# A change to a kernel

A Trainium2 kernel in Tile for eight cores. Each change is traced through the code before it is run; then its result is given, and at the end why.

## The inputs

From the reference program:

~~~python
kernel_name = 'mk_macaron_d1_jaxref_r4_55c593'
_drawn_inputs = setup_float32
def setup_float32(seed: int=0):
    np.random.seed(seed)
    _w = jnp.asarray
    def _L0_attn_setup():
        import jax, jax.numpy as jnp
        import numpy as np
        B, L, D = (4, 512, 512)
        E, N, DT, DC = (1024, 16, 128, 4)
        EPS = 1e-05
        key = jax.random.key(0)
        ks = jax.random.split(key, 12)
        s = lambda k, shape, scale: jax.random.normal(k, shape, jnp.float32) * scale
        return {'x': jax.random.normal(ks[0], (B, L, D), jnp.float32), 'norm_w': jnp.ones((D,), jnp.float32), 'W_skip': s(ks[1], (E, D), 0.02), 'W_in': s(ks[2], (E, D), 0.02), 'conv_w': s(ks[3], (E, 1, DC), 0.1), 'conv_b': jnp.zeros((E,), jnp.float32), 'Wd1': s(ks[4], (DT, E), 0.02), 'Wd2': s(ks[5], (E, DT), 0.02), 'bd2': jnp.zeros((E,), jnp.float32), 'WB': s(ks[6], (N, E), 0.02), 'WC': s(ks[7], (N, E), 0.02), 'A_log': s(ks[8], (E, N), 0.5), 'W_D': jnp.ones((E,), jnp.float32), 'W_out': s(ks[9], (D, E), 0.02)}
    _L0_attn_in = _L0_attn_setup()
    def _L0_ffn_setup():
        import jax, jax.numpy as jnp
        import numpy as np
        def _sparsify_2to4(h):
            B, S, I = h.shape
            g = h.reshape(B, S, I // 4, 4)
            a = jnp.abs(g)
            _, idx = jax.lax.top_k(a, 2)
            pos = jnp.arange(4)
            mask = (pos == idx[..., 0:1]) | (pos == idx[..., 1:2])
            return (g * mask.astype(g.dtype)).reshape(B, S, I)
        key = jax.random.key(0)
        k1, k2, k3, k4 = jax.random.split(key, 4)
        B, S, H, I = (4, 512, 512, 2048)
        x = jax.random.normal(k1, (B, S, H), dtype=jnp.float32)
        w_gate = jax.random.normal(k2, (H, I), dtype=jnp.float32) / np.sqrt(H)
        w_up = jax.random.normal(k3, (H, I), dtype=jnp.float32) / np.sqrt(H)
        w_down = jax.random.normal(k4, (I, H), dtype=jnp.float32) / np.sqrt(I)
        return {'x': x, 'w_gate': w_gate, 'w_up': w_up, 'w_down': w_down}
    _L0_ffn_in = _L0_ffn_setup()
    _d = {'L0_attn_x': _L0_attn_in['x'], 'L0_attn_norm_w': _L0_attn_in['norm_w'], 'L0_attn_W_skip': _L0_attn_in['W_skip'], 'L0_attn_W_in': _L0_attn_in['W_in'], 'L0_attn_conv_w': _L0_attn_in['conv_w'], 'L0_attn_conv_b': _L0_attn_in['conv_b'], 'L0_attn_Wd1': _L0_attn_in['Wd1'], 'L0_attn_Wd2': _L0_attn_in['Wd2'], 'L0_attn_bd2': _L0_attn_in['bd2'], 'L0_attn_WB': _L0_attn_in['WB'], 'L0_attn_WC': _L0_attn_in['WC'], 'L0_attn_A_log': _L0_attn_in['A_log'], 'L0_attn_W_D': _L0_attn_in['W_D'], 'L0_attn_W_out': _L0_attn_in['W_out'], 'L0_ffn_w_gate': _L0_ffn_in['w_gate'], 'L0_ffn_w_up': _L0_ffn_in['w_up'], 'L0_ffn_w_down': _L0_ffn_in['w_down']}
    _x0 = _d['L0_attn_x']
    _d['L0_attn_x'] = jax.random.normal(jax.random.fold_in(jax.random.key(0), 1), (8, 512, 512), dtype=_x0.dtype)
    del _x0
    return _d
def setup_float32(seed=0):
    import zlib
    import numpy as np
    out = dict(_drawn_inputs(seed))
    spreads = {'L0_attn_norm_w': (1.0, 0.2),
     'L0_attn_conv_b': (0.0, 0.1),
     'L0_attn_bd2': (0.0, 0.1),
     'L0_attn_W_D': (1.0, 0.2)}
    factors = {}
    for name, (base, spread) in spreads.items():
        noise = np.random.default_rng([zlib.crc32(name.encode()), seed]).standard_normal(out[name].shape)
        drawn = base * np.exp(spread * noise) if base else spread * noise
        out[name] = jnp.asarray(drawn.astype(out[name].dtype))
    for name, factor in factors.items():
        out[name] = (out[name] * factor).astype(out[name].dtype)
    return out
def setup_inputs():
    return {k: jnp.asarray(v).astype(jnp.bfloat16) for k, v in setup_float32(0).items()}
~~~

## The kernel

This version passes the check below. Parts that the changes do not touch are left out, as marked.

~~~python
import contextlib
import concourse.bass as bass
import concourse.tile as tile
from concourse import mybir
A = mybir.AluOpType
F = mybir.ActivationFunctionType
BF = mybir.dt.bfloat16
F32 = mybir.dt.float32
F16 = mybir.dt.float16
U16 = mybir.dt.uint16
ENG = mybir.EngineType
P = 128
L, D, I, E, N, DT = 512, 512, 2048, 1024, 16, 128
H = L // 2
ET = E // P
HS = 16.0
EPS = 1e-5
NG = 4
S = H + 2
RESET = 1e25
def input_shard_spec():
    return {"L0_attn_x": (("core_a", "core_b", "hbm"), None, None)}
def kernel(tc, ins, outs):
# ... lines 24 to 26 left out
    with (
# ... lines 28 to 32 left out
        tc.tile_pool(name="scr", bufs=1, space=bass.MemoryType.DRAM) as dp,
        tc.manual_schedule(engines={ENG.PE, ENG.Activation, ENG.DVE, ENG.Pool, ENG.SP}),
    ):
        ep0 = early.enter_context(tc.sbuf_pool(name="early0", bufs=1, side="right", reuse_waits="tile"))
        x_sb = ep0.tile([P, 4, D], BF, name="x_sb")
# ... lines 38 to 40 left out
        negA = cp.tile([P, ET, N], F32, name="negA")
        alog = cp.tile([P, ET, N], BF, name="alog")
        with nc.allow_non_contiguous_dma(reason="small parameter"):
            nc.scalar.dma_start(out=alog[:], in_=ins["L0_attn_A_log"].rearrange("(t p) n -> p t n", p=P))
        tiny = cp.tile([P, 4], F32, name="tiny")
# ... lines 46 to 48 left out
        ident = cp.tile([P, P], BF, name="ident")
# ... lines 50 to 54 left out
        mhalf = cp.tile([P, 1], F32, name="mhalf")
        nc.gpsimd.memset(mhalf[:], -0.5)
        ones16 = cp.tile([N, P], BF, name="ones16")
        nc.gpsimd.memset(ones16[:], 1.0)
        wg = [(wp if g < 3 else ep0).tile([P, 4, 512], BF, name=f"wg{g}") for g in range(4)]
        wu = [(wp if g < 3 else ep0).tile([P, 4, 512], BF, name=f"wu{g}") for g in range(4)]
        wd = ep0.tile([P, 4, 4, D], BF, name="wd")
# ... lines 62 to 67 left out
        def params(name, shape, src):
            raw = cp.tile([P, *shape], BF, name=name + "_r")
            with nc.allow_non_contiguous_dma(reason="small parameter"):
                nc.sync.dma_start(out=raw[:], in_=src)
            t = cp.tile([P, *shape], F32, name=name)
            praw[name] = (t, raw)
            return t
# ... lines 75 to 82 left out
        WskT = ep0.tile([P, 4, E], BF, name="WskT")
        xT2 = ep0.tile([P, 4, L], BF, name="xT2")
        ep = early.enter_context(tc.sbuf_pool(name="early", bufs=1, side="right", reuse_waits="tile"))
        WinT = ep.tile([P, 4, E], BF, name="WinT")
        dgc = ep.tile([P, ET, 4, P], BF, name="dgc")
        WoT = wp.tile([P, ET, D], BF, name="WoT")
        Wd1T = ep.tile([P, ET, DT], BF, name="Wd1T")
        Wd2T = ep.tile([P, E], BF, name="Wd2T")
        WBCT = ep.tile([P, ET + 3, 2 * N], BF, name="WBCT")
        dgD = wp.tile([P, ET, P], BF, name="dgD")
        nc.gpsimd.memset(WBCT[:, ET:, :], 0.0)
        for k in range(4):
            nc.sync.dma_start_transpose(out=WinT[:, k, :], in_=ins["L0_attn_W_in"][:, k * P : (k + 1) * P])
        for k in range(4):
            nc.sync.dma_start_transpose(out=WskT[:, k, :], in_=ins["L0_attn_W_skip"][:, k * P : (k + 1) * P])
        for t in range(ET):
            cs = slice(t * P, (t + 1) * P)
            nc.sync.dma_start_transpose(out=WBCT[:, t, 0:N], in_=ins["L0_attn_WB"][:, cs])
            nc.sync.dma_start_transpose(out=WBCT[:, t, N:], in_=ins["L0_attn_WC"][:, cs])
            nc.sync.dma_start_transpose(out=Wd1T[:, t, :], in_=ins["L0_attn_Wd1"][:, cs])
        nc.sync.dma_start_transpose(out=Wd2T[:], in_=ins["L0_attn_Wd2"][:, :])
        for t in range(ET):
            nc.sync.dma_start_transpose(out=WoT[:, t, :], in_=ins["L0_attn_W_out"][:, t * P : (t + 1) * P])
        x1 = rp.tile([P, 4, D], F32, name="x1")
        PT = {}
        for i in range(2):
            PT[6 + i] = pp.tile([P, 512], F32, name=f"B{i}")
        def wides(pool, pre, n):
            for i in range(n):
                PT[f"w{i}"] = pool.tile([P, 4, H], F32, name=f"{pre}w{i}")
        def banks(pool, pre, ids):
            for i in ids:
                PT[i] = pool.tile([P, 512], F32, name=f"{pre}b{i}")
        def wide(i):
            return PT[f"w{i}"][:]
        def bank(i):
            return PT[i][:]
        def ln_stats(src, sp, m, eps, tiles=None):
            if tiles:
                mv, r, ve, st = tiles
            else:
                mv = sp.tile([P, 2], F32, name="mv", tag="mv", bufs=4)
                r = sp.tile([P, 1], F32, name="r", tag="r", bufs=4)
                ve = sp.tile([P, 1], F32, name="ve", tag="ve", bufs=4)
                st = sp.tile([P, 6], F32, name="st", tag="st", bufs=4)
            nc.vector.bn_stats(st[:, :], src[:, m, :])
            nc.vector.bn_aggr(mv[:, :], st[:, :])
            nc.vector.tensor_scalar(ve[:, :], mv[:, 1:2], eps, None, A.add)
            nc.gpsimd.tensor_tensor(r[:, :], ve[:, :], mhalf[:], op=A.pow)
            return mv, r
        def ln_apply(src, dst, m, mvr):
            mv, r = (t if isinstance(t, bass.AP) else t[:] for t in mvr)
            nc.vector.tensor_scalar(dst[:, m, :], src[:, m, :], mv[:, 0:1], r, A.subtract, A.mult)
        def pe_transpose(xln, b, m, strided):
            pt = bank(b).bitcast(BF)[:, 0 : 4 * P].rearrange("p (k c) -> p k c", k=4)
            for k in range(4):
                src = xln[:, m, k::4] if strided else xln[:, m, k * P : (k + 1) * P]
                nc.tensor.transpose(pt[:, k, :], src, ident[:])
            return pt
        def evac(pt, xT, m):
            nc.vector.tensor_copy(xT[:, :, m * P : (m + 1) * P], pt)
        rot = [0]
        def gu_mm(xT, g, c0, w, o=0):
            pts = []
            for w_ in (wg, wu):
# ... lines 148 to 156 left out
                pts.append(pt)
            return pts
        def gu_post(fp, pts, hs, g, c0, w, fast, direct=False):
            pg, pu = pts
            def tl(name, n, dt):
                return fp.tile([P, n, H], dt, name=name, tag=name, bufs=2)[:, :, 0:w]
# ... lines 163 to 165 left out
            if direct:
                nc.vector.scalar_tensor_tensor(h, pu, 1.0 / HS, s, A.mult, A.mult)
            else:
                uv = tl("uv", 4, F16)
                nc.scalar.activation(uv, pu, F.Copy, scale=1.0 / HS)
                nc.vector.tensor_tensor(h, uv, s, op=A.mult)
            key = tl("key", 4, U16)
            for kk in range(4):
# ... lines 174 to 186 left out
            nc.vector.tensor_tensor(mask, key, ta.to_broadcast([P, 4, w]), op=A.is_ge)
            (nc.vector if fast else nc.gpsimd).tensor_tensor(hs[g][:, :, c0 : c0 + w], h, mask, op=A.mult)
        def gu(fp, xT, hs, g, c0, w, fast=False):
            gu_post(fp, gu_mm(xT, g, c0, w), hs, g, c0, w, fast)
        def down_mm(wd, hs, m, b, gs):
            po = bank(b)
            for g in gs:
                for kk in range(4):
                    nc.tensor.matmul(
                        po, hs[g][:, kk, m * P : (m + 1) * P], wd[:, g, kk, :],
                        start=g == 0 and kk == 0, stop=g == 3 and kk == 3, skip_group_check=True,
                    )
            return po
        ALL = range(4)
        f1ps = contextlib.ExitStack()
        with tc.sbuf_pool(name="f1", bufs=1, reuse_waits="tile") as fp:
            p6 = f1ps.enter_context(tc.psum_pool(name="psf1", bufs=1, reuse_waits="tile"))
            wides(p6, "f", 3)
            warm = fp.tile([P, 512], BF, name="warm")
# ... lines 206 to 208 left out
            xln = fp.tile([P, 4, D], BF, name="xln")
            xT = fp.tile([P, 4, L], BF, name="xT")
            hs = [fp.tile([P, 4, L], F16, name=f"hs{g}") for g in range(4)]
            def ln_half(hf):
                ms = (2 * hf, 2 * hf + 1)
                mvs = [ln_stats(x_sb, fp, m, EPS) for m in ms]
                for m, mvr in zip(ms, mvs):
                    ln_apply(x_sb, xln, m, mvr)
            def tr_half(hf):
                for m in (2 * hf, 2 * hf + 1):
                    evac(pe_transpose(xln, 6 + (m + 1) % 2, m, True), xT, m)
# ... lines 220 to 223 left out
            tr_half(1)
            nc.vector.tensor_scalar(negA[:], negA[:], -1.0, -1e-22, A.mult, A.min)
            def mk_dgc(t):
                nc.gpsimd.tensor_tensor(
                    dgc[:, t], ident[:].unsqueeze(1).to_broadcast([P, 4, P]),
                    praw["convw"][1][:, t, :].unsqueeze(2).to_broadcast([P, 4, P]), op=A.mult,
                )
            for g in ALL:
                pts = gu_mm(xT, g, 0, H) if g else pts0
                if g == 2:
                    for t, raw in praw.values():
                        nc.gpsimd.tensor_copy(t[:], raw[:])
                    nc.gpsimd.tensor_scalar(normw[:], normw[:], (1.0 + EPS) ** -0.5, None, A.mult)
                if g >= 2:
                    for t in range(2 * (g - 2), 2 * (g - 1)):
                        mk_dgc(t)
                gu_post(fp, pts, hs, g, 0, H, False)
            for g in ALL:
                pts = gu_mm(xT, g, H, H)
                if g < 3:
                    for t in range(4 + g, 5 + g if g < 2 else 8):
                        mk_dgc(t)
                for W in (WinT, WskT):
                    nc.vector.tensor_scalar(W[:, g, :], W[:, g, :], normw[:, g : g + 1], None, A.mult)
                gu_post(fp, pts, hs, g, H, H, g == 3)
            xln2 = fp.tile([P, 4, D], BF, name="xln2")
            E2 = EPS * EPS / (1.0 + EPS)
            def evac_x1(m, po):
                nc.vector.scalar_tensor_tensor(x1[:, m, :], po, 0.5 * HS, x_sb[:, m, :], A.mult, A.add)
            po = [None] * 4
            po[0] = down_mm(wd, hs, 0, 6, ALL)
            evac_x1(0, po[0])
# ... lines 256 to 263 left out
            def ubank(t):
                return bank(0 if t == 4 else 2 + t % 4)
            def proj(t, cs):
                for k in range(4):
                    nc.tensor.matmul(
                        ubank(t)[:, cs], WinT[:, k, t * P : (t + 1) * P], xT2[:, k, cs],
                        start=k == 0, stop=k == 3, skip_group_check=True,
                    )
# ... lines 272 to 282 left out
            mv3 = ln_stats(x1, fp, 3, E2)
            ln_apply(x1, xln2, 3, mv3)
            for t in range(4):
                proj(t, slice(0, 3 * P))
            pt3 = pe_transpose(xln2, 7, 3, False)
            proj(4, slice(0, 3 * P))
            evac(pt3, xT2, 3)
            for t in range(4):
                proj(t, slice(3 * P, L))
            nc.gpsimd.tensor_tensor(
                dgD[:], ident[:].unsqueeze(1).to_broadcast([P, ET, P]),
                praw["wD"][1][:].unsqueeze(2).to_broadcast([P, ET, P]), op=A.mult,
            )
        with tc.sbuf_pool(name="mam", bufs=1, reuse_waits="tile") as mp:
            u = mp.tile([P, ET, L], BF, name="u")
            gt = mp.tile([P, ET, L], BF, name="gt")
            dgB = mp.tile([P, 2, N, P], BF, name="dgB")
            dgC = mp.tile([P, 2, 2, N, P], BF, name="dgC")
            dgE = mp.tile([P, 2, N - NG, P], BF, name="dgE")
            Bbc = mp.tile([P, NG, H], BF, name="Bbc")
            Cbc = mp.tile([P, NG, 2, H], BF, name="Cbc")
            cbb = mp.tile([P, H], BF, name="cbb")
            dl = mp.tile([P, ET, 3, S], BF, name="dl")
            du = mp.tile([P, ET, L], BF, name="du")
            bt = mp.tile([P, 6, 2 * N, 2], BF, name="bt")
            nc.gpsimd.memset(dl[:, :, 0, H:], 0.0)
            nc.gpsimd.memset(dl[:, :, 2, 1:2], RESET)
            dut, vt = {}, {}
            C2 = mp.tile([N, H], BF, name="C2")
            cbs = mp.tile([N, H], BF, name="cbs")
            def diags(dst, src, n):
                nc.vector.tensor_tensor(
                    dst.rearrange("p n (c w) -> p n c w", w=2),
                    ident[:].rearrange("p (c w) -> p c w", w=2).unsqueeze(1).to_broadcast([P, n, P // 2, 2]),
                    src.unsqueeze(2).to_broadcast([P, n, P // 2, 2]), op=A.mult,
                )
            def mk_dgB(n0, n):
                for lb in range(2):
                    diags(dgB[:, lb, n0 : n0 + n, :], bt[:, 2 + lb, n0 : n0 + n, :], n)
            def pool_dgC(a_, lb):
                for n0 in range(0, N, NG):
                    nc.gpsimd.tensor_tensor(
                        dgC[:, a_, lb, n0 : n0 + NG, :], ident[:].unsqueeze(1).to_broadcast([P, NG, P]),
                        bt[:, (2 if a_ else 4) + lb, N + n0 : N + n0 + NG, 0:1].to_broadcast([P, NG, P]), op=A.mult,
                    )
            def mk_dgE(lb):
                diags(dgE[:, lb], bt[:, lb, NG:N, :], N - NG)
            def mk_dgC(a_, lb):
                diags(dgC[:, a_, lb], bt[:, (2 if a_ else 4) + lb, N:, :], N)
            def s_tr(t):
                dut[t] = mp.tile([P, 2, P], BF, name="duT", tag="duT", bufs=5)
                nc.sync.dma_start_transpose(out=dut[t][:], in_=du[:, t, H:])
            def s_v(t):
                vt[t] = mp.tile([P, H], BF, name="v", tag="v", bufs=2)
                nc.gpsimd.tensor_tensor(vt[t][:], du[:, t, 0:H], cbb[:], op=A.mult)
            with tc.sbuf_pool(name="m1", bufs=1, reuse_waits="tile") as sp:
                p1 = bank(0)
                pBCw = bank(1)
                pBC = pBCw[0 : 2 * N, :]
                ups = {}
                def conv(t):
                    up = ups[t]
                    last = t == ET - 1
                    pet = (3, 1) if last else (1,) if t >= 5 else ()
                    pc = bank(6 + t % 2).rearrange("p (a k) -> p a k", a=2)
                    taps = [(0, 2, 1, 1), (0, 0, 1, 0), (1, 2, 0, 2), (1, 0, 0, 1)]
                    for c in pet:
                        nc.tensor.matmul(
                            pc, dgc[:, t, c, :], up[:, :, (c + 1) // 2 : (c + 1) // 2 + H],
                            start=c == pet[0], stop=False, skip_group_check=True,
                        )
                    for i, (oh, c, ih, off) in enumerate(taps):
                        nc.tensor.matmul(
                            pc[:, oh, :], dgc[:, t, c, :], up[:, ih, off : off + H],
                            start=i == 0 and not pet, stop=i == len(taps) - 1, skip_group_check=True,
                        )
                    src = pc
                    if not last:
                        src = sp.tile([P, 2, H], F32, name="cu", tag="cu", bufs=2)[:]
                        nc.vector.scalar_tensor_tensor(src, up[:, :, 2:], convw[:, t, 3:4], pc, A.mult, A.add)
                        if not pet:
                            nc.vector.scalar_tensor_tensor(src, up[:, :, 1 : 1 + H], convw[:, t, 1:2], src, A.mult, A.add)
                    nc.scalar.activation(
                        u[:, t, :].rearrange("p (a k) -> p a k", a=2), src, F.Silu, bias=convb[:, t : t + 1]
                    )
                def acc(t):
                    st, sp_ = t == 0, t == ET - 1
                    nc.tensor.matmul(p1, Wd1T[:, t, :], u[:, t, :], start=st, stop=sp_, skip_group_check=True)
                    nc.tensor.matmul(pBCw, WBCT[:, t : t + 4, :].rearrange("p t n -> p (t n)"), u[:, t, :], start=st, stop=sp_, skip_group_check=True)
                def evac_up(t):
                    up = ups[t] = sp.tile([P, 2, H + 2], BF, name="up", tag="up", bufs=5)
                    nc.gpsimd.memset(up[:, :, 0:2], 0.0)
                    nc.scalar.copy(up[:, :, 2:], ubank(t).rearrange("p (a k) -> p a k", a=2))
# ... lines 376 to 388 left out
                BC = sp.tile([2 * N, L], BF, name="BC")
                d1 = sp.tile([P, L], BF, name="d1")
# ... lines 391 to 393 left out
                scr = dp.tile([2 * N, L], BF, name="scr")
                nc.sync.dma_start(out=scr[:], in_=BC[:])
                nc.sync.dma_start(out=C2[:], in_=scr[N:, 0:H])
                def ld_B(dst, n0):
                    nc.sync.dma_start(out=dst, in_=scr[n0 : n0 + NG, 0:H].unsqueeze(0).to_broadcast([P, NG, H]))
                ld_B(Bbc[:], 0)
                def ld_C(dst, n0):
                    for a_, c0 in ((1, H), (0, 1)):
                        nc.sync.dma_start(
                            out=dst[:, :, a_, :],
                            in_=scr[N + n0 : N + n0 + NG, c0 : c0 + H].unsqueeze(0).to_broadcast([P, NG, H]),
                        )
                ld_C(Cbc, N - NG)
                def sbank(t):
                    return 2 + t % 4 if t < 6 else t
                def skip_mm(i):
                    t, k = i // 4, i % 4
                    nc.tensor.matmul(
                        bank(sbank(t)), WskT[:, k, t * P : (t + 1) * P], xT2[:, k, :],
                        start=k == 0, stop=k == 3, skip_group_check=True,
                    )
                    if k == 3 and t < 6:
                        nc.vector.tensor_copy(gt[:, t, :], bank(sbank(t)))
                def dview(t):
                    flat = dl[:, t].rearrange("p a s -> p (a s)")
                    return flat[:, 0 : 2 * (S + 1)].rearrange("p (a s) -> p a s", s=S + 1)[:, :, 0:H]
                def delta(t):
                    pd = bank(6 + t % 2)
                    nc.tensor.matmul(pd, Wd2T[:, t * P : (t + 1) * P], d1[:], start=True, stop=True, skip_group_check=True)
                    nc.scalar.activation(
                        dview(t), pd.rearrange("p (a k) -> p a k", a=2), F.Softplus, bias=bd2[:, t : t + 1]
                    )
                def dsum(t):
                    nc.gpsimd.tensor_tensor(dl[:, t, 2, 2 : H + 1], dl[:, t, 0, 1:H], dl[:, t, 1, 2 : H + 1], op=A.add)
                def dmul(t):
                    (nc.gpsimd if t else nc.vector).tensor_tensor(
                        du[:, t, :].rearrange("p (a k) -> p a k", a=2), dview(t),
                        u[:, t, :].rearrange("p (a k) -> p a k", a=2), op=A.mult,
                    )
                def skips(n):
                    pos[0] = min(4 * ET, pos[0] + n)
                    for i in range(pos[0] - n, pos[0]):
                        skip_mm(i)
                pos = [0]
                skips(3)
                for t in range(ET):
                    delta(t)
                    if t == 0:
                        ptb = bank(1).bitcast(BF)[:, 0 : 12 * N].rearrange("p (a n) -> p a n", a=6)
                        for lb in range(6):
                            c0 = lb * P if lb < 4 else 1 + (lb - 4) * P
                            nc.tensor.transpose(ptb[:, lb, :], BC[:, c0 : c0 + P], ident[0 : 2 * N, 0 : 2 * N])
                        nc.vector.tensor_copy(bt[:], ptb.unsqueeze(3).to_broadcast([P, 6, 2 * N, 2]))
                        dsum(0)
                        dmul(0)
                        s_tr(0)
                    skips(1)
                    if t == 1:
                        mk_dgB(0, 4)
                        mk_dgC(1, 0)
                    if t == 4:
                        nc.vector.tensor_tensor(cbs[:], BC[0:N, 0:H], C2[:], op=A.mult)
                    if 1 <= t < 5:
                        dmul(t)
# ... lines 458 to 466 left out
            with (
                tc.sbuf_pool(name="m3z", bufs=1, side="right", reuse_waits="tile") as zp,
                tc.sbuf_pool(name="m3", bufs=1, side="right", reuse_waits="tile") as sp,
            ):
                pyps = contextlib.ExitStack()
                pyp = pyps.enter_context(tc.psum_pool(name="pspy", bufs=1, reuse_waits="tile"))
                banks(pyp, "y", range(2))
                pbps = contextlib.ExitStack()
                wides(pbps.enter_context(tc.psum_pool(name="pspb", bufs=1, reuse_waits="tile")), "p", 2)
                GPT = N // NG
                G = ET * GPT
                at, bet, qt, pbt_, hwt, hTt, pyt, tht = ({} for _ in range(8))
                def s_exp(g):
                    t, n0 = g // GPT, (g % GPT) * NG
                    a = at[g] = sp.tile([P, 3, NG, H], F16, name="a", tag="a", bufs=5)
                    for j in range(NG):
                        rows = 2 if j >= NG - prod(g) else 3
                        nc.scalar.activation(
                            a[:, 0:rows, j, :], dl[:, t, 0:rows, 1 : H + 1], F.Exp, scale=negA[:, t, n0 + j : n0 + j + 1]
                        )
                def prod(g):
                    return (0, 0, NG, NG // 2)[g % GPT] if g >= GPT else 0
                def rpath(g):
                    return g >= GPT and g % GPT != 0
                def s_prod(g):
                    a = at[g]
                    j = NG - prod(g)
                    nc.gpsimd.memset(a[:, 2, j:, 0:1], 0.0)
                    nc.gpsimd.tensor_tensor(a[:, 2, j:, 1:H], a[:, 0, j:, 0 : H - 1], a[:, 1, j:, 1:H], op=A.mult)
                def s_be(g):
                    t, ng = g // GPT, g % GPT
                    b = bet[g] = sp.tile([P, NG, H], BF, name="be", tag="be", bufs=2)
                    nc.gpsimd.tensor_tensor(
                        b[:], (bb[ng] if g < GPT and ng else Bbc)[:],
                        du[:, t, 0:H].unsqueeze(1).to_broadcast([P, NG, H]), op=A.mult,
                    )
                def s_py(t):
                    py = pyt[t] = bank(t % 2)
                    nc.tensor.matmul(py, dgD[:, t, :], u[:, t, :], start=True, stop=False, skip_group_check=True)
                    nc.tensor.matmul(py[:, 0:H], ident[:], vt[t][:], start=False, stop=False, skip_group_check=True)
                def s_q(g):
                    t, n0 = g // GPT, (g % GPT) * NG
                    q = qt[g] = sp.tile([P, NG, H], BF, name="q", tag="q", bufs=2)
                    if rpath(g):
                        nc.vector.tensor_tensor(
                            q[:], at[g][:, 1], du[:, t, 0:H].unsqueeze(1).to_broadcast([P, NG, H]), op=A.mult
                        )
                        rT = qt[g] = sp.tile([P, NG, 2, P], BF, name="rT", tag="rT", bufs=4)
                        nc.sync.dma_start_transpose(
                            out=rT[:].rearrange("p n b e -> p (n b) e"), in_=q[:].rearrange("p n k -> p (n k)")
                        )
                    else:
                        nc.vector.tensor_tensor(q[:], at[g][:, 1], bet[g][:], op=A.mult)
                def s_pb(g):
                    t, n0 = g // GPT, (g % GPT) * NG
                    q = qt[g]
                    pb = pbt_[g] = wide(g % 2)
                    for j in range(0, NG, 2):
                        for lb in range(2):
                            nc.tensor.matmul(
                                pb[:, j : j + 2, lb * P : (lb + 1) * P], dut[t][:, lb, :],
                                dgB[:, lb, n0 + j : n0 + j + 2, :], start=lb == 0, stop=False, skip_group_check=True,
                            )
                    if rpath(g):
                        for j in range(NG):
                            for lb in range(2):
                                nc.tensor.matmul(
                                    pb[:, j, lb * P : (lb + 1) * P], q[:, j, lb, :], dgE[:, lb, n0 + j - NG, :],
                                    start=False, stop=True, skip_group_check=True,
                                )
                        return
                    for j in range(0, NG, 2):
                        nc.tensor.matmul(pb[:, j : j + 2, :], ident[:], q[:, j : j + 2, :], start=False, stop=True, skip_group_check=True)
                def s_scan(g):
                    t, n0 = g // GPT, (g % GPT) * NG
                    a = at[g]
                    hw = hwt[g] = zp.tile([P, 2, NG, H], BF, name="hw", tag="hw", bufs=4)
                    nc.vector.tensor_tensor_scan(
                        hw[:, 1].rearrange("p n k -> p (n k)"), a[:, 2].rearrange("p n k -> p (n k)"),
                        pbt_[g].rearrange("p n k -> p (n k)"), 0.0, A.mult, A.add,
                    )
                def w_pool(g):
                    return 1 <= g < G - 2 and (g < 6 or g % GPT != 3)
                def s_w(g, eng):
                    hTt[g] = zp.tile([P, 2, NG, 2, P], BF, name="hT", tag="hT", bufs=5)
                    eng.tensor_tensor(hwt[g][:, 0], at[g][:, 0], hwt[g][:, 1], op=A.mult)
                    if g >= GZ:
                        for a_ in (1, 0):
                            nc.vector.tensor_tensor(
                                hTt[g][:, a_].rearrange("p n b e -> p n (b e)"), hwt[g][:, a_], Cbc[:, :, a_, :], op=A.mult
                            )
                def s_hT(g, a_=None):
                    dst, src = hTt[g], hwt[g]
                    if a_ is None:
                        nc.sync.dma_start_transpose(
                            out=dst[:].rearrange("p a n b e -> p (a n b) e"), in_=src[:].rearrange("p a n k -> p (a n k)")
                        )
                    else:
                        nc.sync.dma_start_transpose(
                            out=dst[:, a_].rearrange("p n b e -> p (n b) e"), in_=src[:, a_].rearrange("p n k -> p (n k)")
                        )
                def s_acc(g):
                    fin = g % GPT == GPT - 1 and g != G - 1 or g == G - 2
                    t, n0 = g // GPT, (g % GPT) * NG
                    py, hT = pyt[t], hTt[g]
                    for a_ in (1, 0):
                        for j in range(NG):
                            last = fin and j == NG - 1 and a_ == 0
                            if g >= GZ:
                                z = hT[:, a_, j].rearrange("p b e -> p (b e)")
                                c0, w = (H, H) if a_ else (1, H - 1)
                                nc.tensor.matmul(
                                    py[:, c0 : c0 + w], ident[:], z[:, 0:w], start=False, stop=last, skip_group_check=True
                                )
                                continue
                            for lb in range(2):
                                c0 = H + lb * P if a_ else 1 + lb * P
                                w = P - 1 if not a_ and lb else P
                                nc.tensor.matmul(
                                    py[:, c0 : c0 + w], hT[:, a_, j, lb, :], dgC[:, a_, lb, n0 + j, 0:w],
                                    start=False, stop=last and lb == 1, skip_group_check=True,
                                )
                def s_tanh(t):
                    th = tht[t] = sp.tile([P, L], BF, name="th", tag="th", bufs=2)
                    nc.scalar.activation(th[:], gt[:, t, :], F.Tanh, scale=0.5)
                def s_out(t):
                    for hf in range(2) if t == ET - 1 else range(1):
                        cs = slice(hf * H, (hf + 1) * H) if t == ET - 1 else slice(0, L)
                        th = tht[t][:, cs]
                        nc.vector.scalar_tensor_tensor(th, th, 1.0, pyt[t][:, cs], A.add, A.mult)
                        nc.vector.tensor_tensor(gt[:, t, cs], th, gt[:, t, cs], op=A.mult)
                OB = (6, 7, 4, 5)
                def outproj(m, ts):
                    for t in ts:
                        nc.tensor.matmul(
                            bank(OB[m]), gt[:, t, m * P : (m + 1) * P], WoT[:, t, :],
                            start=t == 0, stop=t == ET - 1, skip_group_check=True,
                        )
                def x1_add(m):
                    nc.vector.scalar_tensor_tensor(x1[:, m, :], bank(OB[m]), 0.5, x1[:, m, :], A.mult, A.add)
                def ok(g):
                    return 0 <= g < G
                LAG = 4
                QS = 3
                GZ = G - 1
                accd = [0]
                def accs(upto):
                    while accd[0] <= upto:
                        g = accd[0]
                        s_acc(g)
                        if g % GPT == GPT - 1:
                            outs_due.append(g // GPT)
                        accd[0] += 1
                def keep_warm(n):
                    for _ in range(n):
                        nc.tensor.matmul(wide(0)[:, 0:2, :], ident[:], WoT[:, 0, :], start=True, stop=True, skip_group_check=True)
                def leads(i):
                    if i < 2:
                        return (i + 1,)
                    if i < 4:
                        return (2 * i - 1, 2 * i)
                    return (i + 3,)
                outs_due = []
                done = []
                for i in range(-3, G):
                    if ok(i + 4) and i > -3:
                        s_exp(i + 4)
                    if i == -3:
                        s_exp(0)
                        bb = {}
                        for ng in range(1, GPT):
                            bb[ng] = sp.tile([P, NG, H], BF, name="bb", tag="rT", bufs=4)
                            ld_B(bb[ng][:], ng * NG)
                        s_be(0)
                        s_be(1)
                        s_v(0)
                        dsum(1)
                        s_be(2)
                        dmul(5)
                        s_exp(1)
                    elif i == -2:
                        s_be(3)
                        dmul(6)
                        dmul(7)
                    elif i == -1:
                        s_q(0)
                        s_pb(0)
                        for t in range(1, 5):
                            s_tr(t)
                    elif ok(i + 4) and not rpath(i + 4):
                        s_be(i + 4)
                    if i >= QS and ok(i + 1):
                        s_pb(i + 1)
                    if ok(i):
                        s_scan(i)
                        if ok(i - 1) and 3 <= i < G - 2:
                            s_hT(i - 1)
                        for g in leads(i):
                            if ok(g):
                                s_q(g)
                        if ok(i - 1) and i < 3:
                            s_hT(i - 1)
                        if i < QS:
                            s_pb(i + 1)
                        if not w_pool(i):
                            s_w(i, nc.vector)
                        if w_pool(i):
                            s_w(i, nc.gpsimd)
                        for g in leads(i):
                            if ok(g) and prod(g):
                                s_prod(g)
                        if i == G - 2:
                            s_hT(i - 1)
                            s_hT(i)
                        if i % GPT == 1 and 2 + i // GPT < ET:
                            dsum(2 + i // GPT)
                        if i < 3:
                            mk_dgC(*((0, 0), (1, 1), (0, 1))[i])
                        if 2 <= i < 4:
                            nc.vector.tensor_copy(gt[:, 4 + i, :], bank(4 + i))
                        if i == 3:
                            mk_dgE(1)
                        if i % GPT == GPT - 2:
                            s_tanh(i // GPT)
                    if i >= 2 * GPT and i % GPT == 0 and i // GPT + 3 < ET:
                        s_tr(i // GPT + 3)
                    if ok(i + 2) and i + 2 > 0 and (i + 2) % GPT == 0:
                        s_v((i + 2) // GPT)
                    due, outs_due[:] = list(outs_due), []
                    for t in due:
                        s_out(t)
                    if i == G - 1:
                        keep_warm(4)
                    accs(i - LAG + (i >= G - 2))
                    if i >= 0 and i % GPT == 1:
                        s_py(i // GPT)
                    for t in done:
                        outproj(0, [t])
                        outproj(1, [t])
                    done = due
                accs(G - 3)
                for t in outs_due:
                    s_out(t)
                s_acc(G - 1)
# ... lines 711 to 722 left out
                x1_add(0)
                mv0 = ln_stats(x1, None, 0, EPS, (fst[:, 0:2], fst[:, 2:3], fst[:, 3:4], fst[:, 4:10]))
                x1_add(1)
                xln0 = sp.tile([P, 1, D], BF, name="th", tag="th", bufs=2)
                ln_apply(x1, xln0, 0, mv0)
                mv1 = ln_stats(x1, None, 1, EPS, (fst[:, 10:12], fst[:, 12:13], fst[:, 13:14], fst[:, 14:20]))
                outproj(3, range(5))
                pt0 = pe_transpose(xln0, 6, 0, True)
# ... lines 731 to 734 left out
        ):
            mine = gp.tile([P, 4, D], BF, name="mine")
            pieces = [(0, 0, D), (1, 0, D), (2, 0, D), (3, 0, D // 2), (3, D // 2, D)]
            every = [gp.tile([P, 8, c1 - c0], BF, name=f"every{j}") for j, (m, c0, c1) in enumerate(pieces)]
            for w_, wr, nm in ((wg, wgr, "wg3b"), (wu, wur, "wu3b")):
                w_[3] = fp.tile([P, 4, 512], BF, name=nm)
                nc.sync.dma_start(out=w_[3][:], in_=wr[:, :, 3 * 512 :])
            wd2 = fp.tile([P, 4, 4, D], BF, name="wd2")
            for g in range(4):
                nc.sync.dma_start(out=wd2[:, g, :, :], in_=wdr[g])
            xln = fp.tile([P, 4, D], BF, name="xlnb")
            xT = fp.tile([P, 4, L], BF, name="xTb")
            hs = [fp.tile([P, 4, L], F16, name=f"hsb{g}") for g in range(4)]
# ... lines 748 to 756 left out
            rot[0] = 0
            with tc.collective(replica_groups=[list(range(8))], shared_outs=[e[:] for e in every], sems=5) as cc:
                orr = out.rearrange("r (m p two) d -> two m p r d", two=2, p=P)
                def finish(m, po, first=0):
                    for j, (m_, c0, c1) in enumerate(pieces):
                        if m_ != m or c0 != first:
                            continue
                        nc.vector.scalar_tensor_tensor(
                            mine[:, m, c0:c1], po[:, c0:c1], 0.5 * HS, x1[:, m, c0:c1], A.mult, A.add
                        )
                        inc = cc.remote_dma_broadcast_einops(
                            every[j][:], mine[:, m, c0:c1], remote_sem=cc.sems[j], repeat="R p f -> S p R f"
                        )
                        cc.wait_inc(cc.sems[j], inc, acquire=[every[j][:]])
                        nc.sync.dma_start(out=orr[m // 2, m % 2][:, :, c0:c1], in_=every[j][:])
                def gate_up(g, w_, i, c0, w, o):
                    pt = wide(i)[:, :, o : o + w]
                    for kk in range(4):
                        for k in range(4):
                            nc.tensor.matmul(
                                pt[:, kk, :], w_[g][:, k, kk::4], xT[:, k, c0 : c0 + w],
                                start=k == 0, stop=k == 3, skip_group_check=True,
                            )
# ... lines 780 to 796 left out
                for g in range(1, 4):
                    gu_post(fp, pts1 if g == 1 else gu_mm(xT, g, 0, H), hs, g, 0, H, False)
                for g in ALL:
                    gu(fp, xT, hs, g, H, P, fast=True)
# ... lines 801 to 810 left out
                def down3(c0, g):
                    for kk in range(4):
                        nc.tensor.matmul(
                            half[c0][:, c0 : c0 + D // 2], hs[g][:, kk, 3 * P :], wd2[:, g, kk, c0 : c0 + D // 2],
                            start=g == 0 and kk == 0, stop=g == 3 and kk == 3, skip_group_check=True,
                        )
                for g in range(3):
# ... lines 818 to 824 left out
~~~

## The check

Each version is built for the chip and then run in the instruction-level simulator with its race detector on. The run must end, and the outputs must be finite and agree with the reference within bounds. A version can fail by a data race, a semaphore race, a deadlock, NaN or inf, wrong values, a read of memory that it has not written, or a refusal by the build. The simulator fills memory that was never written with NaN and refuses most reads of bytes that still belong to an earlier tile. Tile gives a tile its slot at its first write; tiles of one tag take their slots in the order in which the code first writes them, while other ready work may be reordered; a deadlock over slots is found when the kernel is built.

## Change 1, to the kernel above

~~~diff
--- before.py
+++ after.py
@@ -298,7 +298,7 @@
             gt = mp.tile([P, ET, L], BF, name="gt")
             dgB = mp.tile([P, 2, N, P], BF, name="dgB")
             dgC = mp.tile([P, 2, 2, N, P], BF, name="dgC")
-            dgE = mp.tile([P, 2, N - NG, P], BF, name="dgE")
+            dgE = mp.tile([P, 2, N, P], BF, name="dgE")
             Bbc = mp.tile([P, NG, H], BF, name="Bbc")
             Cbc = mp.tile([P, NG, 2, H], BF, name="Cbc")
             cbb = mp.tile([P, H], BF, name="cbb")
@@ -326,11 +326,11 @@
                         bt[:, (2 if a_ else 4) + lb, N + n0 : N + n0 + NG, 0:1].to_broadcast([P, NG, P]), op=A.mult,
                     )
             def mk_dgE(lb):
-                diags(dgE[:, lb], bt[:, lb, NG:N, :], N - NG)
+                diags(dgE[:, lb], bt[:, lb, 0:N, :], N)
             def mk_dgC(a_, lb):
                 diags(dgC[:, a_, lb], bt[:, (2 if a_ else 4) + lb, N:, :], N)
             def s_tr(t):
-                dut[t] = mp.tile([P, 2, P], BF, name="duT", tag="duT", bufs=5)
+                dut[t] = mp.tile([P, 2, P], BF, name="duT", tag="duT", bufs=8)
                 nc.sync.dma_start_transpose(out=dut[t][:], in_=du[:, t, H:])
             def s_v(t):
                 vt[t] = mp.tile([P, H], BF, name="v", tag="v", bufs=2)
@@ -487,7 +487,7 @@
                 def prod(g):
                     return (0, 0, NG, NG // 2)[g % GPT] if g >= GPT else 0
                 def rpath(g):
-                    return g >= GPT and g % GPT != 0
+                    return g >= GPT
                 def s_prod(g):
                     a = at[g]
                     j = NG - prod(g)
@@ -495,15 +495,22 @@
                     nc.gpsimd.tensor_tensor(a[:, 2, j:, 1:H], a[:, 0, j:, 0 : H - 1], a[:, 1, j:, 1:H], op=A.mult)
                 def s_be(g):
                     t, ng = g // GPT, g % GPT
-                    b = bet[g] = sp.tile([P, NG, H], BF, name="be", tag="be", bufs=2)
+                    b = bet[g] = zp.tile([P, 2, NG, H], BF, name="hT", tag="hT", bufs=5)[:, 0]
                     nc.gpsimd.tensor_tensor(
-                        b[:], (bb[ng] if g < GPT and ng else Bbc)[:],
+                        b, (bb[ng] if g < GPT and ng else Bbc)[:],
                         du[:, t, 0:H].unsqueeze(1).to_broadcast([P, NG, H]), op=A.mult,
                     )
                 def s_py(t):
                     py = pyt[t] = bank(t % 2)
                     nc.tensor.matmul(py, dgD[:, t, :], u[:, t, :], start=True, stop=False, skip_group_check=True)
                     nc.tensor.matmul(py[:, 0:H], ident[:], vt[t][:], start=False, stop=False, skip_group_check=True)
+                late = {}
+                def pe_tr(g):
+                    return g > GPT and g % GPT == 0
+                def s_rT(eng, rT, q):
+                    eng.dma_start_transpose(
+                        out=rT[:].rearrange("p n b e -> p (n b) e"), in_=q[:].rearrange("p n k -> p (n k)")
+                    )
                 def s_q(g):
                     t, n0 = g // GPT, (g % GPT) * NG
                     q = qt[g] = sp.tile([P, NG, H], BF, name="q", tag="q", bufs=2)
@@ -512,11 +519,12 @@
                             q[:], at[g][:, 1], du[:, t, 0:H].unsqueeze(1).to_broadcast([P, NG, H]), op=A.mult
                         )
                         rT = qt[g] = sp.tile([P, NG, 2, P], BF, name="rT", tag="rT", bufs=4)
-                        nc.sync.dma_start_transpose(
-                            out=rT[:].rearrange("p n b e -> p (n b) e"), in_=q[:].rearrange("p n k -> p (n k)")
-                        )
+                        if pe_tr(g):
+                            late[g] = (rT, q)
+                        else:
+                            s_rT(nc.sync, rT, q)
                     else:
-                        nc.vector.tensor_tensor(q[:], at[g][:, 1], bet[g][:], op=A.mult)
+                        nc.vector.tensor_tensor(q[:], at[g][:, 1], bet[g], op=A.mult)
                 def s_pb(g):
                     t, n0 = g // GPT, (g % GPT) * NG
                     q = qt[g]
@@ -531,7 +539,7 @@
                         for j in range(NG):
                             for lb in range(2):
                                 nc.tensor.matmul(
-                                    pb[:, j, lb * P : (lb + 1) * P], q[:, j, lb, :], dgE[:, lb, n0 + j - NG, :],
+                                    pb[:, j, lb * P : (lb + 1) * P], q[:, j, lb, :], dgE[:, lb, n0 + j, :],
                                     start=False, stop=True, skip_group_check=True,
                                 )
                         return
@@ -546,10 +554,15 @@
                         pbt_[g].rearrange("p n k -> p (n k)"), 0.0, A.mult, A.add,
                     )
                 def w_pool(g):
-                    return 1 <= g < G - 2 and (g < 6 or g % GPT != 3)
+                    return 1 <= g < G - 2
                 def s_w(g, eng):
                     hTt[g] = zp.tile([P, 2, NG, 2, P], BF, name="hT", tag="hT", bufs=5)
-                    eng.tensor_tensor(hwt[g][:, 0], at[g][:, 0], hwt[g][:, 1], op=A.mult)
+                    if g >= 6 and w_pool(g) and g % GPT == 3:
+                        j = NG // 2
+                        nc.vector.tensor_tensor(hwt[g][:, 0, :j], at[g][:, 0, :j], hwt[g][:, 1, :j], op=A.mult)
+                        eng.tensor_tensor(hwt[g][:, 0, j:], at[g][:, 0, j:], hwt[g][:, 1, j:], op=A.mult)
+                    else:
+                        eng.tensor_tensor(hwt[g][:, 0], at[g][:, 0], hwt[g][:, 1], op=A.mult)
                     if g >= GZ:
                         for a_ in (1, 0):
                             nc.vector.tensor_tensor(
@@ -657,6 +670,8 @@
                         s_be(i + 4)
                     if i >= QS and ok(i + 1):
                         s_pb(i + 1)
+                    for g in list(late):
+                        s_rT(nc.scalar, *late.pop(g))
                     if ok(i):
                         s_scan(i)
                         if ok(i - 1) and 3 <= i < G - 2:
@@ -688,8 +703,8 @@
                             mk_dgE(1)
                         if i % GPT == GPT - 2:
                             s_tanh(i // GPT)
-                    if i >= 2 * GPT and i % GPT == 0 and i // GPT + 3 < ET:
-                        s_tr(i // GPT + 3)
+                    if 2 <= i < 5:
+                        s_tr(i + 3)
                     if ok(i + 2) and i + 2 > 0 and (i + 2) % GPT == 0:
                         s_v((i + 2) // GPT)
                     due, outs_due[:] = list(outs_due), []
~~~

### Trace

1. The diff, hunk by hunk.
- `dgE` grows from 12 to 16 rows in pool `mam`.
- `mk_dgE` fills 16 rows from `bt[:, lb, 0:N, :]`. Tag `duT` goes from 5 to 8 slots.
- `rpath` now also holds for g = 4, 8, ..., 28.
- `s_be` takes its tile from tag `hT` in `zp` (5 slots), and tag `be` is removed.
- New are `late`, `pe_tr` and `s_rT`. For g = 8, 12, ..., 28 the `rT` transpose is deferred.
- The `dgE` index becomes `n0 + j`.
- `w_pool` widens, and `s_w` splits its product between VectorE and GpSimd.
- The deferred transposes are issued with `s_rT(nc.scalar, ...)`.
- `s_tr(5..7)` moves to i = 2, 3, 4.

2. Constants. NG = 4, GPT = 4, G = 32, QS = 3, LAG = 4, H = 256. `leads` gives i=0:(1), i=1:(2), i=2:(3,4), i=3:(5,6), and (i+3) from i=4 on.

3. `dgE` writers and readers.
- `mk_dgE(1)` is printed at i == 3, ahead of `s_pb(4)`? In iteration 3, `if i >= QS and ok(i + 1): s_pb(i + 1)` comes first, so `s_pb(4)` is traced at the top of i = 3. `mk_dgE(1)` is traced later in the same iteration.
- Before the change `rpath(4)` was false, and the first reader of `dgE` was `s_pb(5)` at i = 4, after `mk_dgE(1)`.
- After the change `rpath(4)` is true, so `s_pb(4)` runs `matmul(pb[:, j, lb*P:(lb+1)*P], q[:, j, lb, :], dgE[:, lb, n0 + j, :])` for lb = 0 and 1, with n0 = 0 and j = 0..3.
- `dgE[:, 1, 0:4, :]` is therefore read at the top of i = 3.

4. Who writes `dgE[:, 1]` before that read?
- The loop lines for i = -3..2 hold `mk_dgC` at i < 3 and no `mk_dgE`. The hunk near `if i == 3: mk_dgE(1)` leaves that call where it was.
- `mk_dgE(0)` is not printed. Lines 458 to 466 are left out, and their content is not guessed.
- The function's only writer for lb = 1 in the printed code is the call at i == 3, which follows `s_pb(4)` in program order.
- Tile draws dependencies from the traced order, so this pair is read-then-write: the VectorE `diags` write waits for the matmuls that read.
- The matmuls of group 4 with lb = 1 therefore read bytes of `dgE` that have not been written under that name.
- `mam` opens after `f1` closes, so those bytes either still belong to an earlier tile or were never written. This holds on every schedule.

5. The order of `s_pb` calls, checked again by hand.
- i=-1: `s_pb(0)`.
- i=0, 1, 2: the `i < QS` branch gives `s_pb(1)`, `s_pb(2)`, `s_pb(3)`. All have g < 4, so none takes the rpath.
- i=3: the top call is `s_pb(4)`, then `s_scan(3)`, `s_hT(2)`, `s_q(5)`, `s_q(6)`, `s_w(3)`, `s_prod(6)`, the copy of `gt[:, 7]`, and then `mk_dgE(1)`.
- `qt[4]` was set at i = 2 by `s_q(4)`. `pe_tr(4)` is false because 4 > 4 fails, so its transpose went out on `nc.sync`.
- The finding of step 4 stands. The first bad read is j = 0, lb = 1: `dgE[:, 1, 0, :]`.

6. Slots of tag `hT`, which a build would test earlier.
- First writes in order: be0, be1, be2 (i=-3), be3 (i=-2). That is 4 of 5 slots. The branch `not rpath(i + 4)` no longer fires for i ≥ 0.
- `hTt[g]` is first written by `s_hT(g)` in iteration g+1.
- be0 is last read by `s_q(0)` at i=-1, be1 at i=0, be2 at i=1, and be3 at i=2.
- hT0, written at i=1, takes the fifth slot. hT1 (i=2, after the leads) takes a freed be slot, and so do hT2 (i=3), hT3 (i=4) and hT4 (i=5).
- hT5, written at i=6, needs hT0 released. `accs(i - 4)` traces `s_acc(0)` at i=4, which is earlier. No cycle arises here.

7. Slots of tags `rT` (4) and `q` (2).
- bb1..bb3 are read by `s_be` at i=-3 and i=-2 and are then free.
- rT4 is written at i=2, rT5 and rT6 at i=3, rT7 at i=4. rT4 is released by `s_pb(4)` at i=3.
- `s_q(8)` runs at i=5, and rT8 is first written at i=6, after `s_pb(7)`. By then rT4..rT7 all have their readers traced.
- `s_pb(8)` is at i=7, after that write.
- q8 is held until the transpose at i=6. q9 is written later in i=6 and reuses q7's slot. q10 at i=7 reuses q8's slot, whose reader is already traced.
- Last case: `s_q(28)` at i=25, transpose at i=26, `s_pb(28)` at i=27.
- Every slot wait points backwards in program order.

8. Transposes on a second queue.
- The Trainium skill, "DMA: Bandwidth & Descriptors", lists the DMA transpose as legal from SP or ACT. It warns that transposes from the two streams in flight together corrupt each other.
- Tile serialises transposing DMAs of different streams. The added waits tie the ACT transpose to SP transposes traced earlier or later.
- The first such transpose is at i=6, well after the read in step 4. Its neighbours on ScalarE are `s_exp(10)` before it and `s_tanh(1)` after it.
- Whether `manual_schedule` changes that serialisation, the Trainium skill does not say. Any fault there is met later.

9. `duT`.
- There are eight tiles and eight slots, so no slot waits.
- `s_tr(5)` at i=2 reads `du[:, 5, H:]`, written by `dmul(5)` at i=-3. `s_tr(6)` and `s_tr(7)` read what `dmul(6)` and `dmul(7)` wrote at i=-2. All writers precede their readers.

10. Split `s_w`.
- For g = 7, 11, ..., 27, VectorE writes `hwt[g][:, 0, :2]` and GpSimd writes `[:, 0, 2:]`. The bytes are disjoint and all operands are in SBUF.
- g = 31 fails `w_pool` and takes the whole product on VectorE.
- `prod(g)` for g % 4 == 3 is 2, and it touches only `a[:, 2]`.

11. Space, in bytes per partition.
- `dgE` grows from 2·12·128·2 = 6144 to 8192, which is +2048.
- `duT` grows by 3·512 = +1536.
- Tag `be` drops 2·2048 = −4096 from `m3`.
- The be tile in tag `hT` is 2·4·256·2 = 4096, equal to the `hT` size 2·4·2·128·2 = 4096.
- During the scan phase the net is −512. During `m1`, `mam` is 3584 larger. The total cannot be formed from the printed pools, so a refusal for space is possible but not shown.

12. Values. `dgE[:, lb, n0 + j]` with rows 0..15 from `bt[:, lb, 0:N]` matches the old pairing, where row n − 4 held state n. The index tops out at 15, which is in bounds.

13. Weighing.
- No slot deadlock or illegal operand follows from the printed lines.
- The certain fault is that widening `rpath` to g = 4 makes `s_pb(4)`, at the top of i = 3, read `dgE[:, 1, 0:4, :]` before `mk_dgE(1)` writes it later in that iteration.
- A space refusal in the `m1` phase would come earlier but is only possible. A two-queue transpose fault would come later.
- The forecast is that the version builds and the simulator stops on that matmul's read of memory not yet written for `dgE`. If the read were let through, NaN would spread from the scan of group 4 instead.

Verdict before the run: it reads memory that it has not written, or goes out of bounds (chance of passing: 4 in 100).

### Result

The version read memory that it had not written, or went out of bounds.

~~~text
concourse.bass_interp.WorkerFailure: Worker process crashed during simulation: 1 (exit code 1), 2 (exit code 1), 3 (exit code 1), 4 (exit code 1), 5 (exit code 1), 6 (exit code 1), 7 (exit code 1), 8 (exit code 1)
Worker 1 raised RuntimeError: Attempt to read data for sbuf tensor dgE_953 (id: 158) accessed memory that's potentially conflicting with
- mn_705 (line 162, id: 124)
(The other workers' errors are in this exception's `raised`, and on stderr.)
~~~

## Why change 1 failed

Another version passed the same check. Against the failing version:

~~~diff
--- before.py
+++ after.py
@@ -695,11 +695,11 @@
                             s_hT(i)
                         if i % GPT == 1 and 2 + i // GPT < ET:
                             dsum(2 + i // GPT)
-                        if i < 3:
-                            mk_dgC(*((0, 0), (1, 1), (0, 1))[i])
+                        if i in (0, 1, 3):
+                            mk_dgC(*((0, 0), (1, 1), None, (0, 1))[i])
                         if 2 <= i < 4:
                             nc.vector.tensor_copy(gt[:, 4 + i, :], bank(4 + i))
-                        if i == 3:
+                        if i == 2:
                             mk_dgE(1)
                         if i % GPT == GPT - 2:
                             s_tanh(i // GPT)
~~~

Tile orders accesses to a tile as the code traces them, so a writer traced after a reader does not feed it. That the read found foreign bytes comes from the message; the order comes from the code.

The change makes `rpath(4)` true. At i = 3, `if i >= QS and ok(i + 1): s_pb(i + 1)` traces `s_pb(4)`, whose matmuls read `dgE[:, lb, n0 + j, :]` for lb = 0, 1 and rows 0..3. `if i == 3: mk_dgE(1)` comes later in that iteration, so `dgE[:, 1]` still holds bytes of `mn_705`, a `tl` tile of `gu_post`. The message names the tile `dgE` but no instruction. In the printed code only `s_pb` reads `dgE`, and the lb = 1 matmuls of `s_pb(4)` are the only reads of `dgE[:, 1]` traced before its fill. In the original kernel `g % GPT != 0` kept group 4 off `dgE`, and the first reader was `s_pb(5)` at i = 4.

The repair's `if i == 2: mk_dgE(1)` puts the write ahead of `s_pb(4)`, which is a cure. Moving `mk_dgC(0, 1)` to i = 3 leaves it ahead of `s_acc(0)` at i = 4; it is likely not needed for the cure (not run apart).

A chip would be harmed: the matmuls would add products of stale bytes into columns 128..255 of `pb`, which `s_scan(4)` consumes (not run).

The trace in hindsight. Steps 3 and 4 decided it, with the right cause. Step 4 relied on left-out lines for `mk_dgE(0)`; of the fills of `dgE` the repair moves only `mk_dgE(1)`, and it passes.

False:
- Step 5, "the top call is `s_pb(4)`": `s_exp(7)` precedes it.
- Step 6, "first written by `s_hT(g)` in iteration g+1": hT30 is written at i = 30, and hT31 by `s_w(31)` at i = 31.
- Step 10, "touches only `a[:, 2]`": `s_prod` also reads `a[:, 0]` and `a[:, 1]`.
- Step 13, "NaN would spread from the scan of group 4": the message shows bytes of an earlier tile, so a read let through would have met stale data there, not the NaN fill of memory never written.

Settled: the build found space and no slot deadlock, and the bytes belonged to an earlier tile. The passing version keeps the `nc.scalar` transposes of step 8; its simulator pass settles nothing about them on the chip.

To carry over. When a predicate such as `rpath` is widened so that an earlier trip of a software-pipelined loop takes another path, find the new first reader of each table on that path. Check that its fill, placed at a fixed trip, is traced before that reader, including the order within one iteration.
